# A change to a kernel

A Trainium2 kernel in raw Bass for eight cores. Each change is traced through the code before it is run; then its result is given, and at the end why.

## The inputs

From the reference program:

~~~python
kernel_name = 'mk_prb_d1_jaxref_r4_0fa56d'
~~~

The reference program's inputs, by name, type and shape, before any split over the cores:

~~~text
L0_attn_hidden_states: float32 [1, 2048, 512]
L0_attn_Wq: float32 [512, 512]
L0_attn_Wk: float32 [512, 512]
L0_attn_Wv: float32 [512, 512]
L0_attn_Wo: float32 [512, 512]
L0_attn_Wg1: float32 [16, 512]
L0_attn_Wg2: float32 [512, 16]
L0_attn_o_norm_weight: float32 [16]
L0_ffn_A: float32 [8, 64, 512]
L0_ffn_B: float32 [8, 512, 64]
L0_ffn_Wr: float32 [8, 512]
L0_ffn_br: float32 [8]
~~~

## The kernel

This version passes the check below. Parts that the changes do not touch are left out, as marked.

~~~python
from contextlib import ExitStack
import numpy as np
import concourse.bass as bass
from concourse import mybir
CORES = 8
P = 128
S = 2048
D = 512
NH = 32
HD = 16
HH = HD // 2
CH = 64
NCH = S // CH
TOPK = 4
NE = 8
RANK = 64
KT = D // P
ST = S // P
BW = 512
NB = S // BW
NQ = S // CORES
QT = NQ // P
VW = HD + 1
NPART = 3
SLOTS = 6
KR = SLOTS * HD
PART_ROWS = ((0, 3 * HD), (3 * HD, 5 * HD), (5 * HD, 6 * HD))
RING = 4
HB = 4
NHB = NH // HB
NEG = -1e30
MASK = -float(2 ** 46)
SENT = 3.0e38
HIT = 2.0e38
RMS_EPS = 1e-6
LN_EPS = 1e-5
# ... lines 37 to 39 left out
ALU = mybir.AluOpType
ACT = mybir.ActivationFunctionType
AX = mybir.AxisListType
Q_AT = {"C": 0, "D": CH, "B": 2 * CH, "A": 3 * CH}
KEYS = {"A": (192, 512), "B": (128, 1024), "C": (64, 1536), "D": (0, 2048)}
RUN0 = [("B", i) for i in range(2)] + [("C", i) for i in range(3)]
RUN1 = [("A", 0)] + [("D", i) for i in range(4)]
NP_ = len(RUN0)
assert all(KEYS[q][1] == BW * sum(1 for r in RUN0 + RUN1 if r[0] == q) for q in "ABCD")
def q_range(j):
    if j == 0:
        return 0, 128
    if j < 6:
        return 0, 256
    if j < 9:
        return 0, 192
    if j < 13:
        return 0, 128
    return 64, 128
GROUPS = [[[1, 2], [3, 4]], [[5, 0, 9], [6, 7, 10]], [[8, 11, 12, 13], [14, 15]]]
NG = len(GROUPS)
QUAD = {1: 0, 2: 1, 3: 2, 4: 3, 5: 0, 0: 1, 9: 2, 6: 1, 7: 2, 10: 3, 8: 3, 11: 3, 12: 2, 13: 0, 14: 0, 15: 1}
TILE_AT = {}
WIDTH = []
# ... lines 64 to 71 left out
PV_ORDER = [[j for b in banks for j in b] for banks in GROUPS]
PV_FIRST = {1, 2, 3, 4}
PV_LAST = {14, 15, 12, 11}
V_BANKS = (0, 1, 6)
W_MEAN = (6, 0)
ROW_BANK = 1
TURN_BANK = 6
WARM_UP = 16
UNITS = [(1, g, n) for n in range(3) for g in range(2)] + [(0, 0, 0), (0, 1, 0)] + [(1, g, 3) for g in range(2)]
NU = len(UNITS)
def first_unit(n):
    return UNITS.index((1, 0, n))
FOLDS_BEFORE_V = (1, 2, 4, 4)
DVE_RES = (NU - 2, NU - 1)
DVE_LOW = (NU - 1,)
def unit_width(u):
    return BW if UNITS[u][0] else NQ
def wait(eng, sem, value):
    if value > 0:
        eng.wait_ge(sem, value)
def loop_misc(h):
    uses = []
    if (h + 7) % HB == 0 and 2 <= (h + 7) // HB < NHB:
        uses.append(("gates", (h + 7) // HB))
    if 1 <= h + 1 < NH:
        uses.append(("max", h + 1))
    if h >= HB and h % HB == 0:
        uses.append(("merge", h // HB - 1))
    return uses
MISC_USES = [("low rank", 0), ("logits", 0), ("km turned", 0), ("km ordered", 0), ("gates", 0), ("gates", 1), ("masks", 0),
             ("max", 0)]
for _h in range(NH + 1):
    MISC_USES += loop_misc(_h)
def misc_at(what, i):
    return MISC_USES.index((what, i))
def masks_at(h):
    return misc_at("masks", 0) if h < HB else misc_at("max", h - 2)
def rows_of(h):
    return (h, h + 2) if h and HB <= h + 2 < NH else (h,)
def build(nc, x, xt, xq, wqkv, wlr, wg2, wo, wa, wb, onorm, br, rope, ropeq, krows, cbias, fut, perm, identf, identb, tri,
          own, pick, sel, means, out):
    q_parts = nc.dram_tensor("q_parts", (NPART, NH, HD, NQ), BF16, kind="Internal").ap()
    k_parts = nc.dram_tensor("k_parts", (NPART, NH, HD, S), BF16, kind="Internal").ap()
    m_parts = nc.dram_tensor("m_parts", (NPART, NH, HD, NCH), BF16, kind="Internal").ap()
# ... lines 116 to 118 left out
    with ExitStack() as ctx:
        def sb(name, shape, dt):
            return ctx.enter_context(nc.sbuf_tensor(name, shape, dt))
        def sem(name):
            return ctx.enter_context(nc.semaphore(name))
        ps = ctx.enter_context(nc.psum_tensor("ps", [P, 8, BW], F32))
        ARENA = 15750
        arena = sb("arena", [P, ARENA], F32)
        place = {"A": 0, "B": 0}
        def carve(stage, words):
            at = place[stage]
            place[stage] = at + words
            assert place[stage] <= ARENA, (stage, place)
            return arena[:, at:at + words]
# ... lines 133 to 141 left out
        cbias_sb = sb("cbias_sb", [P, QT, NCH], F32)
# ... lines 143 to 148 left out
        qstack = sb("qstack", [P, NH, NQ], BF16)
        mstack = sb("mstack", [P, NH, NCH], BF16)
# ... lines 151 to 166 left out
        LP = NE + 7
# ... lines 168 to 180 left out
        PROBS = 3
        prob = carve("B", PROBS * 2 * BW).rearrange("p (s c) -> p s c", s=PROBS)
        stage = carve("B", 2 * HB * NQ).rearrange("p (s c) -> p s c", s=2 * HB)
# ... lines 184 to 188 left out
        merged = carve("B", 2 * NQ).rearrange("p (s c) -> p s c", s=2)
        GW = NCH + TOPK
        gate = carve("B", HB * QT * GW).rearrange("p (h t c) -> p h t c", h=HB, t=QT)
# ... lines 192 to 195 left out
        sel_sb = carve("B", 2 * 32).rearrange("p (s k) -> p s k", s=2)
# ... lines 197 to 208 left out
        sq_at = [sq_first[:, NQ * i:NQ * (i + 1)] for i in range(NHB // 2)] + [late[:, NQ * i:NQ * (i + 1)] for i in range(NHB // 2)]
# ... lines 210 to 265 left out
        ld_q = sem("ld_q")
        ld_m = sem("ld_m")
        ld_stack = [sem(f"ld_stack{i}") for i in range(RING)]
        b_init = sem("b_init")
        misc_done = sem("misc_done")
        misc_read = sem("misc_read")
        tk_step = sem("tk_step")
        mk_step = sem("mk_step")
        mask_ready = sem("mask_ready")
        s1_done = sem("s1_done")
        s1_read = sem("s1_read")
        mx_step = sem("mx_step")
        mx_ready = sem("mx_ready")
# ... lines 279 to 297 left out
        sq_done = sem("sq_done")
# ... lines 299 to 316 left out
        def pbank(u, half):
            return ps[:, 2 + (2 * u + half) % 4, 0:unit_width(u)]
        S1 = [ps[:, b, :] for b in range(2)]
        def s2_pair(i):
            b = 2 + 2 * (i % 2)
            return ps[:, b:b + 2, :].rearrange("p b c -> p (b c)")
        PV = ps[:, 6, 0:NQ]
        MISC = ps[:, 7, :]
        MISCB = MISC.bitcast(BF16)
        block = ctx.enter_context(nc.Block())
        def lowest(ops, eng, v):
            wd = unit_width(v)
            eng.wait_ge(mid_done, v + 1)
            wait(eng, lo_done, v)
            ops.tensor_tensor(parts[:, v % 4, :, 2, 0:wd], rot[:, v % 4, :, 0:wd], parts[:, v % 4, :, 1, 0:wd],
                              ALU.subtract).then_inc(lo_done, 1)
        def residual(ops, eng, v):
            w, g, n = UNITS[v]
            wd = unit_width(v)
            eng.wait_ge(hi_done, v + 1)
            wait(eng, ks_done, sum(1 for i in UNITS[:v + 1] if i[0]))
            wait(eng, res_done, v)
            ops.tensor_tensor(rot[:, v % 4, :, 0:wd], rot[:, v % 4, :, 0:wd], parts[:, v % 4, :, 0, 0:wd],
                              ALU.subtract).then_inc(res_done, 1)
        def masked(ops, eng, bt):
            eng.wait_ge(tk_step, 3 * bt + 3)
            mq = maskq[:, HB * bt:HB * bt + HB, :, :]
            ops.tensor_scalar(mq, ghit[:, :, :, 0:NCH], HIT, MASK, ALU.is_lt, ALU.mult).then_inc(mk_step, 1)
            eng.wait_ge(mk_step, bt + 1)
            ops.tensor_tensor(mq, mq, fut_sb[:].unsqueeze(1).broadcast_to((P, HB, QT, NCH)), ALU.add).then_inc(mask_ready, 1)
        @block.sync
        def _(sp):
            def load_x(b):
                sp.dma_start(x_sb, xr[:, 4 * b:4 * b + 4, :]).then_inc(ld_x[b], 16)
            def load_xt(b):
                sp.wait_ge(x_split, KT * b)
                sp.dma_start(xt_sb, xt[:, :, b * BW:(b + 1) * BW]).then_inc(ld_xt, 16)
            def load_rope(n):
                sp.dma_start(cs[:, n % 2], rope[:, :, n * BW:(n + 1) * BW]).then_inc(ld_rope[n % 2], 16)
# ... lines 356 to 365 left out
            def load_queries_side():
                sp.dma_start(wq_sb, wqkv[0]).then_inc(ld_wq, 16)
                sp.dma_start(csq, ropeq).then_inc(ld_ropeq, 16)
                sp.dma_start(wlr_sb, wlr).then_inc(ld_small, 16)
                sp.dma_start(br_sb, br.partition_broadcast(P)).then_inc(ld_small, 16)
                sp.dma_start(perm_sb[0:NCH, :], perm).then_inc(ld_small, 16)
                sp.dma_start(wg2_sb[0:HD, :], wg2).then_inc(ld_gate, 16)
# ... lines 373 to 376 left out
            def load_parts(dst, src, done):
                for a, (r0, r1) in enumerate(PART_ROWS):
                    n = (r1 - r0) // HD
                    sp.dma_start(dst[r0:r1], src[a].unsqueeze(1).broadcast_to((HD, n) + tuple(src.shape[2:]))).then_inc(done, 16)
            def load_stack(h):
                load_parts(kstack[:, h % RING, :], k_parts[:, h], ld_stack[h % RING])
            def store_parts(u):
                w, g, n = UNITS[u]
                sp.wait_ge(lo_done, u + 1)
                wd = unit_width(u)
                dst = (q_parts, k_parts)[w]
                for half in range(2):
                    sp.dma_start(
                        dst[:, 16 * g:16 * g + 16].rearrange("a h (d two) c -> two (h d) a c", two=2)
                        [half][:, :, n * BW:n * BW + wd],
                        parts[:, u % 4, half, :, 0:wd]).then_inc(st_part[u % 4], 16)
# ... lines 393 to 452 left out
        def _(pe):
            def keep_busy(n):
                pe.wait_ge(mean_set, 1)
                for _ in range(n):
                    pe.matmul(ps[:, 5, 0:P], mean_sb, mean_sb, start=True, stop=True)
            def weight_mean(i):
                if i == 1:
                    pe.wait_ge(ld_wv, 16)
                for k in range(KT):
                    if i == 0:
                        pe.wait_ge(ld_wk[k], 16)
                    mm = pe.matmul(ps[:, W_MEAN[i], :], mean_sb, raw[:, i, k, :], start=(k == 0), stop=(k == KT - 1))
                mm.then_inc(w_mean, 1)
            def spread(n):
                if n == 0:
                    pe.wait_ge(ld_id, 16)
                pe.wait_ge(ln_inv, n + 1)
                wait(pe, v_read, (0, 4, 8, 8)[n])
                for t in range(4):
                    mm = pe.matmul(ps[:, ROW_BANK, t * P:(t + 1) * P], rstd[:, n, t:t + 1].broadcast_to((P, P)), idf[:],
                                   start=True, stop=True)
                mm.then_inc(spread_done, 1)
            def turn_queries():
                pe.wait_ge(xq_ready, 1)
                for k in range(KT):
                    for t in range(QT):
                        mm = pe.transpose(ps[:, TURN_BANK + k // 2, (k % 2) * NQ + t * P:(k % 2) * NQ + (t + 1) * P],
                                          x_sb[:, t, k * P:(k + 1) * P], idf[:])
                mm.then_inc(tp_done, 1)
            def project_first(u):
                for k in range(KT):
                    pe.wait_ge(wl_done, k + 1)
                    pe.wait_ge(x_split, k + 1)
                    for half in range(2):
                        m = 2 * UNITS[u][1] + half
                        for a, b in ((wh, xh), (wl, xh), (wh, xl)):
                            mm = pe.matmul(pbank(u, half), a[:, 0, k, m * P:(m + 1) * P], b[:, 0, k, :],
                                           start=(k == 0 and a is wh and b is xh), stop=(k == KT - 1 and b is xl))
                mm.then_inc(proj_done, 1)
# ... lines 492 to 505 left out
            def project_queries(u):
                pe.wait_ge(ld_wq, 16)
                pe.wait_ge(xnq_ready, 1)
                wait(pe, proj_read, u - 1)
                for half in range(2):
                    m = 2 * UNITS[u][1] + half
                    for k in range(KT):
                        mm = pe.matmul(pbank(u, half), wq_sb[:, k, m * P:(m + 1) * P], xnq[:, k, :],
                                       start=(k == 0), stop=(k == KT - 1))
                mm.then_inc(proj_done, 1)
            def v_tile(t):
# ... lines 517 to 521 left out
                if t == V_BANKS.index(TURN_BANK):
                    pe.wait_ge(xnq_ready, 1)
                wait(pe, v_read, t + 1 - len(V_BANKS))
                for k in range(KT):
                    for a, b in ((xh, wh), (xh, wl), (xl, wh)):
                        mm = pe.matmul(ps[:, V_BANKS[t % len(V_BANKS)], :], a[:, n % 2, k, at:at + P], b[:, 1, k, :],
                                       start=(k == 0 and a is xh and b is wh), stop=(k == KT - 1 and a is xl))
                mm.then_inc(v_done, 1)
            def misc_free(what, i):
                wait(pe, misc_read, misc_at(what, i))
            def low_rank():
                pe.wait_ge(ld_small, 48)
                for k in range(KT):
                    mm = pe.matmul(MISC[0:24, 0:NQ], wlr_sb[:, k, :], xnq[:, k, :], start=(k == 0), stop=(k == KT - 1))
                mm.then_inc(misc_done, 1)
            def turn_logits():
                misc_free("logits", 0)
                for t in range(QT):
                    mm = pe.transpose(MISC[:, 24 * t:24 * t + 24], lr[0:24, t * P:(t + 1) * P], idf[0:24, 0:24])
                mm.then_inc(misc_done, 1)
            def gates(bt):
                misc_free("gates", bt)
                pe.wait_ge(ld_m, 96)
                for r in range(HB):
                    for t in range(QT):
                        h, at = HB * bt + r, (QT * r + t) * NCH
                        mm = pe.matmul(MISC[:, at:at + NCH], qstack[0:KR, h, t * P:(t + 1) * P], mstack[0:KR, h, :],
                                       start=True, stop=True)
                mm.then_inc(misc_done, 1)
            def first_masks():
                pe.wait_ge(mask_ready, 1)
                misc_free("masks", 0)
                for h in range(HB):
                    for t in range(QT):
                        at = (QT * h + t) * P
                        mm = pe.transpose(MISCB[KR:P, at:at + P], maskq[:, h, t, :], idb[:], tile_position=(0, KR))
                mm.then_inc(misc_done, 1)
            def max_rows(h):
                heads = rows_of(h)
                pe.wait_ge(mask_ready, heads[-1] // HB + 1)
                pe.wait_ge(mx_ready, h + 1)
                misc_free("max", h)
                for n, i in enumerate(heads):
                    for t in range(QT):
                        at = (QT * n + t) * P
                        mm = pe.transpose(MISCB[KR:P, at:at + P], maskq[:, i, t, :], idb[:], tile_position=(0, KR))
                mm.then_inc(misc_done, 1)
            def merge(bt):
                pe.wait_ge(pv_read, HB * (bt + 1))
                misc_free("merge", bt)
                for r in range(HB):
                    mm = pe.matmul(MISC[32 * r:32 * r + 32, 0:NQ], sel_sb[:, bt % 2, :], stage[:, (HB * bt + r) % (2 * HB), :],
                                   start=True, stop=True, tile_position=(0, 32 * r))
                mm.then_inc(misc_done, 1)
            def piece(h, n):
                i = NP_ * h + n
                wait(pe, s1_read, i - 1)
                if n == 0:
                    pe.wait_ge(misc_read, masks_at(h) + 1)
                    pe.wait_ge(ld_stack[h % RING], 48 * (h // RING + 1))
                    if h == 0:
                        pe.wait_ge(ld_rows, 16)
                for quad in range(4):
                    q, r = (RUN0, RUN1)[quad // 2][n]
                    at, o = 32 * quad, S1[i % 2][32 * quad:32 * quad + 32, :]
                    key, q0 = KEYS[q][0] + BW * r, Q_AT[q] + 32 * (quad % 2)
                    mm = pe.matmul(o, qstack[0:P - 1, h, q0:q0 + 32], kstack[0:P - 1, h % RING, key:key + BW],
                                   start=True, stop=(r > 0), tile_position=(0, at))
                for quad in range(4):
                    at, o = 32 * quad, S1[i % 2][32 * quad:32 * quad + 32, :]
                    if (RUN0, RUN1)[quad // 2][n][1] == 0:
                        mm = pe.matmul(o[:, 0:CH], idb[:, at:at + 32], tri_sb[:], start=False, stop=True, tile_position=(0, at))
                mm.then_inc(s1_done, 1)
            def scores(h, g):
                i = NG * h + g
                wait(pe, exp_done, i - 1)
                if i == 1:
                    pe.wait_ge(e_read, QT)
                if g == 0:
                    pe.wait_ge(misc_read, misc_at("max", h) + 1)
                dst = s2_pair(i)
                for j in PV_ORDER[g]:
                    at, (q0, q1) = TILE_AT[j][1], q_range(j)
                    mm = pe.matmul(dst[:, at:at + q1 - q0], kstack[:, h % RING, j * P:(j + 1) * P], qstack[:, h, q0:q1],
                                   start=True, stop=(j > 1))
                    if j <= 1:
                        mm = pe.matmul(dst[:, at + P * j:at + P * j + P], idb[:], own_sb[:, j, :], start=False, stop=True)
                mm.then_inc(s2_done, 1)
            def values(h, g):
                i = NG * h + g
                pe.wait_ge(exp_done, i + 1)
                if g == 0:
                    wait(pe, pv_read, h)
                for j in PV_ORDER[g]:
                    at, (q0, q1), r = TILE_AT[j][1], q_range(j), QUAD[j]
                    mm = pe.matmul(PV[32 * r:32 * r + VW, q0:q1], v4[:, h, j, :], prob[:, i % PROBS, at:at + q1 - q0],
                                   start=(j in PV_FIRST), stop=(j in PV_LAST), tile_position=(0, 32 * r))
                mm.then_inc(pv_done, 1)
            def turn_means():
                pe.wait_ge(ks_done, 8)
                misc_free("km turned", 0)
                for i in range(4):
                    mm = pe.transpose(MISC[0:NCH, i * P:(i + 1) * P], ksum[:, i, :], idf[:])
                mm.then_inc(misc_done, 1)
            def order_means():
                misc_free("km ordered", 0)
                for i in range(4):
                    mm = pe.matmul(MISC[:, i * NCH:(i + 1) * NCH], kmT[0:NCH, i * P:(i + 1) * P], perm_sb[0:NCH, :],
                                   start=True, stop=True)
                mm.then_inc(misc_done, 1)
            def turn_weights():
                pe.wait_ge(ew_wide, 1)
                for j in range(KT):
                    for t in range(QT):
                        mm = pe.transpose(ps[:, 4 + j // 2, (j % 2) * NQ + t * P:(j % 2) * NQ + (t + 1) * P],
                                          ewx[:, t, 2 * j:2 * j + 2, :].rearrange("p e r -> p (e r)"), idf[:])
                    mm.then_inc(ewb_done, 1)
            def gate_factor():
                pe.wait_ge(proj_read, NU)
                pe.wait_ge(ld_gate, 32)
                for j in range(KT):
                    pe.matmul(ps[:, 2 + j // 2, (j % 2) * NQ:(j % 2 + 1) * NQ], wg2_sb[0:HD, j * P:(j + 1) * P], lr[0:HD, :],
                              start=True, stop=True).then_inc(g_done, 1)
# ... lines 645 to 682 left out
            def expert(m):
                if m == 0:
                    pe.wait_ge(sig_done, 2)
                    pe.wait_ge(wa_split, 1)
                    pe.wait_ge(xn_split, 1)
                for k in range(KT):
                    for a, b in ((wah, xnh), (wal, xnh), (wah, xnl)):
                        mm = pe.matmul(ps[:, 2 + m // 2, (m % 2) * NQ:(m % 2 + 1) * NQ], a[:, k, m * P:(m + 1) * P],
                                       b[:, k, :], start=(k == 0 and a is wah and b is xnh), stop=(k == KT - 1 and b is xnl))
                mm.then_inc(h_done, 1)
            def expert_output(t, k):
                if t == 0 and k == 0:
                    pe.wait_ge(ewb_read, 2)
                    pe.wait_ge(ld_wb, 16)
                pe.wait_ge(hm_done, k // 2 + 1)
                mm = pe.matmul(ps[:, 4 + t, :], hm[:, k, t * P:(t + 1) * P], wb_sb[:, k, :], start=(k == 0), stop=(k == KT - 1))
                if k == KT - 1:
                    mm.then_inc(e_done, 1)
            expert(0)
            expert(1)
            pe.wait_ge(ld_q, 96)
            pe.wait_ge(ld_const, 16 * 6)
            gates(0)
            expert(2)
            gates(1)
            expert(3)
            expert_output(0, 0)
            expert_output(0, 1)
            first_masks()
            expert_output(1, 0)
            pe.wait_ge(v_read, ST)
# ... lines 714 to 729 left out
            def mean_squares(batches):
                pe.wait_ge(sq_done, max(batches) + 1)
                for bt in batches:
                    r = 32 * (bt // 2)
                    mm = pe.matmul(ps[r:r + 32, 1, 0:NQ], means_sb[:, bt % 2, :], sq_at[bt], start=(bt % 2 == 0),
                                   stop=(bt % 2 == 1), tile_position=(0, r))
                mm.then_inc(ms_done, 1)
            def turn_squares(i):
                pe.wait_ge(ms_read, i + 1)
                rows = 32 * (KT - 1 + i)
                for t in range(QT):
                    mm = pe.transpose(ps[:, i, NQ + t * P:NQ + t * P + rows], ms_sb[0:rows, t * P:(t + 1) * P],
                                      idf[0:rows, 0:rows])
                mm.then_inc(ms_turned, 1)
            def widen(j):
                pe.wait_ge(norm_done, 1 if j < KT - 1 else 2)
                if j == 2:
                    pe.wait_ge(exp_done, NG * NH)
                for t in range(QT):
                    mm = pe.matmul(ps[:, 2 + j, t * P:(t + 1) * P],
                                   wide[:, t, P * j:P * j + P], idf[:], start=True, stop=True)
                mm.then_inc(wide_done, 1)
            def output(j):
                pe.wait_ge(wo_split, 1)
                pe.wait_ge(z_split, j + 1)
                for t in range(QT):
                    for a, b in ((zh, woh), (zh, wol), (zl, woh)):
                        mm = pe.matmul(ps[:, 6 * t, :], a[:, j, t * P:(t + 1) * P], b[:, j, :], start=(j == 0 and a is zh and b is woh),
                                       stop=(j == KT - 1 and a is zl))
                    if j == KT - 1:
                        mm.then_inc(o_done, 1)
            for h in range(NH + 1):
                uses = loop_misc(h)
                if h < NH:
                    scores(h, 0)
                for what, i in uses:
                    if what == "gates":
                        gates(i)
                if h + 2 < NH:
                    piece(h + 2, 0)
                if h >= 1:
                    values(h - 1, 1)
                if h + 2 < NH:
                    piece(h + 2, 1)
                if h >= 1:
                    values(h - 1, 2)
                if h < NH:
                    scores(h, 1)
                    scores(h, 2)
                if h + 2 < NH:
                    piece(h + 2, 2)
                for what, i in uses:
                    if what == "max":
                        max_rows(i)
                if h + 2 < NH:
                    piece(h + 2, 3)
                if h == NH - 2:
                    pe.wait_ge(s1_read, NP_ * NH)
                    mean_squares([0, 2, 4, 6, 1, 3, 5])
                if h == NH - 1:
                    turn_squares(0)
                if h < NH:
                    values(h, 0)
                if h + 2 < NH:
                    piece(h + 2, 4)
                for what, i in uses:
                    if what == "merge":
                        merge(i)
                if h == HB - 1:
                    pe.wait_ge(ld_b, 16 * 4)
            mean_squares([NHB - 1])
            for j in range(KT - 1):
                widen(j)
            turn_squares(1)
# ... lines 804 to 808 left out
        def _(act):
            def deviations(n):
                act.wait_ge(ln_step, 3 * n + 3)
                nc.scalar.activation(rstd[:, n, :], rstd[:, n, :], ACT.Sqrt).then_inc(ln_sqrt, 1)
            def token_high(b, k):
                if b == 0:
                    act.wait_ge(ld_xt0[k], 16)
                else:
                    act.wait_ge(ld_xt, 16 * b)
                if b > 1 and k == 0:
                    act.wait_ge(v_done, 4 * (b - 1))
                nc.scalar.copy(xh[:, b % 2, k, :], xt_sb[:, k, :]).then_inc(xh_done, 1)
            def weight_high(k):
                act.wait_ge(w_centred, k + 1)
                nc.scalar.copy(wh[:, 0, k, :], raw[:, 0, k, :]).then_inc(wh_done, 1)
            def query_rows():
                act.wait_ge(tp_done, 1)
                turned = ps[:, TURN_BANK:TURN_BANK + 2, :].rearrange("p b (k c) -> p (b k) c", c=NQ)
                nc.scalar.copy(xnq[:, :, 0:CH], turned[:, :, CH:2 * CH])
                nc.scalar.copy(xnq[:, :, CH:2 * CH], turned[:, :, 0:CH])
                nc.scalar.copy(xnq[:, :, 2 * CH:NQ], turned[:, :, 2 * CH:NQ]).then_inc(xnq_ready, 1)
            def v_copy(t):
                if t == 0:
                    act.wait_ge(ones_set, 1)
                if t % 4 == 0:
                    act.wait_ge(ln_inv, t // 4 + 1)
                act.wait_ge(v_done, t + 1)
                nc.scalar.activation(v4[:, :, t, 0:HD], ps[:, V_BANKS[t % len(V_BANKS)], :].rearrange("p (h d) -> p h d", h=NH),
                                     ACT.Copy, scale=rstd[:, t // 4, t % 4:t % 4 + 1]).then_inc(v_read, 1)
            def high(u):
                wd = unit_width(u)
                act.wait_ge(rot_done, u + 1)
                if u >= 4:
                    act.wait_ge(st_part[u % 4], 32 * (u // 4))
                nc.scalar.copy(parts[:, u % 4, :, 0, 0:wd], rot[:, u % 4, :, 0:wd]).then_inc(hi_done, 1)
            def middle(u):
                wd = unit_width(u)
                act.wait_ge(res_done, u + 1)
                nc.scalar.copy(parts[:, u % 4, :, 1, 0:wd], rot[:, u % 4, :, 0:wd]).then_inc(mid_done, 1)
# ... lines 848 to 922 left out
            def first_mask_rows():
                act.wait_ge(misc_done, misc_at("masks", 0) + 1)
                nc.scalar.copy(qstack[KR:P, 0:HB, :].rearrange("p h c -> p (h c)"), MISCB[KR:P, :]).then_inc(misc_read, 1)
            def max_rows(h):
                act.wait_ge(misc_done, misc_at("max", h) + 1)
                heads = rows_of(h)
                nc.scalar.copy(qstack[KR:P, h:heads[-1] + 1:2, :],
                               MISCB[KR:P, 0:NQ * len(heads)].rearrange("p (h c) -> p h c", c=NQ)).then_inc(misc_read, 1)
            def hidden(i):
                act.wait_ge(h_done, 2 * i + 2)
                act.wait_ge(lo_done, NU)
                nc.scalar.copy(hm[:, 2 * i:2 * i + 2, :].rearrange("p k c -> p (k c)"), ps[:, 2 + i, :]).then_inc(h_read, 1)
            def expert_sums(t):
                act.wait_ge(e_done, t + 1)
                nc.scalar.copy(esum[:, t, :], ps[:, 4 + t, :]).then_inc(e_read, 1)
            hidden(0)
            hidden(1)
# ... lines 940 to 943 left out
            def exponential(h, g):
                i = NG * h + g
                act.wait_ge(s2_done, i + 1)
                wait(act, pv_done, i - PROBS + 1)
                nc.scalar.activation(prob[:, i % PROBS, 0:WIDTH[g]], s2_pair(i)[:, 0:WIDTH[g]], ACT.Exp,
                                     scale=float(HD) ** -0.5).then_inc(exp_done, 1)
            def evacuate(h):
                act.wait_ge(pv_done, NG * (h + 1))
                if h >= 2 * HB:
                    act.wait_ge(misc_done, misc_at("merge", h // HB - 2) + 1)
                nc.scalar.copy(stage[:, h % (2 * HB), :], PV).then_inc(pv_read, 1)
            def merged_rows(bt):
                act.wait_ge(misc_done, misc_at("merge", bt) + 1)
                nc.scalar.activation(sq_at[bt], MISC[:, 0:NQ], ACT.Square).then_inc(sq_done, 1)
                wait(act, u_done, bt - 1)
                nc.scalar.copy(merged[:, bt % 2, :], MISC[:, 0:NQ]).then_inc(misc_read, 1)
            def roots(i):
                act.wait_ge(ms_turned, i + 1)
                quarters = slice(0, KT - 1) if i == 0 else slice(KT - 1, KT)
                turned = ps[:, i, NQ:2 * NQ].rearrange("p (t j n) -> p t j n", t=QT, n=32)
                nc.scalar.activation(norm.rearrange("p t (j n) -> p t j n", j=KT)[:, :, quarters, :],
                                     turned[:, :, quarters, 0:2 * HB], ACT.Sqrt).then_inc(sqrt_done, 1)
            for h in range(NH + 1):
                uses = loop_misc(h)
                if h < NH:
                    exponential(h, 0)
                if 1 <= h < NH - 2:
                    evacuate(h - 1)
                if h == NH:
                    roots(0)
                if h < NH:
                    exponential(h, 1)
                for what, i in uses:
                    if what == "max":
                        max_rows(i)
                if h < NH:
                    exponential(h, 2)
                for what, i in uses:
                    if what == "merge":
                        merged_rows(i)
            def output_high(j):
                act.wait_ge(z_done, j + 1)
                nc.scalar.copy(zh[:, j, :], z[:, j, :]).then_inc(z_high, 1)
            act.wait_ge(ms_done, 2)
            nc.scalar.copy(ms_sb[32 * (KT - 1):P, :], ps[32 * (KT - 1):P, 1, 0:NQ]).then_inc(ms_read, 1)
            output_high(0)
            roots(1)
# ... lines 991 to 994 left out
        def _(dve):
            def centre(k):
                dve.wait_ge(w_mean, 1)
                nc.vector.tensor_tensor(raw[:, 0, k, :], raw[:, 0, k, :], ps[:, W_MEAN[0], :], ALU.subtract).then_inc(w_centred, 1)
            def centre_pair(i):
                dve.wait_ge(w_mean, 2)
                nc.vector.tensor_tensor(raw[:, 1, 2 * i:2 * i + 2, :], raw[:, 1, 2 * i:2 * i + 2, :],
                                        ps[:, W_MEAN[1], :].unsqueeze(1).broadcast_to((P, 2, D)), ALU.subtract).then_inc(w_centred, 1)
            def statistics(n):
                dve.wait_ge(ld_x[n], 16)
                for t in range(4):
                    cp = nc.vector.bn_stats(stats[:, t, :], x_sb[:, t, :])
                cp.then_inc(ln_step, 1)
                dve.wait_ge(ln_step, 3 * n + 1)
                for t in range(4):
                    cp = nc.vector.bn_aggr(mv[:, t, :], stats[:, t, :])
                cp.then_inc(ln_step, 1)
                dve.wait_ge(ln_step, 3 * n + 2)
                nc.vector.tensor_scalar(rstd[:, n, :], mv[:, :, 1], LN_EPS, None, ALU.add).then_inc(ln_step, 1)
            def inverse_deviations(n):
                dve.wait_ge(ln_sqrt, n + 1)
                nc.vector.reciprocal(rstd[:, n, :], rstd[:, n, :]).then_inc(ln_inv, 1)
            def normalise_queries():
                dve.wait_ge(ln_inv, 1)
                for t in range(QT):
                    cp = nc.vector.tensor_scalar(x_sb[:, t, :], x_sb[:, t, :], mv[:, t, 0:1], rstd[:, 0, t:t + 1],
                                                 ALU.subtract, ALU.mult)
                cp.then_inc(xq_ready, 1)
            def fold(n):
                dve.wait_ge(ld_rope[n % 2], 16 * (n // 2 + 1))
                dve.wait_ge(spread_done, n + 1)
                nc.vector.tensor_tensor(cs[:, n % 2], cs[:, n % 2], ps[:, ROW_BANK, :].unsqueeze(1).broadcast_to((P, 2, BW)),
                                        ALU.mult).then_inc(folded, 1)
# ... lines 1028 to 1043 left out
            def route_weight():
                dve.wait_ge(rt_exp, 1)
                nc.vector.tensor_reduce(lsum, lexp, AX.X, ALU.add).then_inc(rt_step, 1)
                dve.wait_ge(rt_step, 4)
                nc.vector.tensor_scalar(lsum, lsum, float(RANK), None, ALU.mult).then_inc(rt_step, 1)
                dve.wait_ge(rt_step, 5)
                nc.vector.reciprocal(lsum, lsum).then_inc(rt_step, 1)
                dve.wait_ge(rt_step, 6)
                nc.vector.scalar_tensor_tensor(out=ew[:], in0=lghit[:, :, 0:NE], scalar=HIT,
                                               in1=lsum.unsqueeze(2).broadcast_to((P, QT, NE)),
                                               op0=ALU.is_equal, op1=ALU.mult).then_inc(rt_step, 1)
            def weight_low(k):
                dve.wait_ge(wh_done, k + 1)
                nc.vector.tensor_tensor(wl[:, 0, k, :], raw[:, 0, k, :], wh[:, 0, k, :].bitcast(F32), ALU.subtract).then_inc(wl_done, 1)
            def token_low(b, k):
                n = KT * b + k
                dve.wait_ge(xh_done, n + 1)
                nc.vector.tensor_tensor(xl[:, b % 2, k, :], xt_sb[:, k, :], xh[:, b % 2, k, :].bitcast(F32),
                                        ALU.subtract).then_inc(x_split, 1)
# ... lines 1063 to 1079 left out
            def key_sums(v):
                w, g, n = UNITS[v]
                dve.wait_ge(rot_done, v + 1)
                nc.vector.tensor_reduce(ksum[:, 2 * g:2 * g + 2, 8 * n:8 * n + 8],
                                        rot[:, v % 4].rearrange("p a (c k) -> p a c k", k=CH), AX.X,
                                        ALU.add).then_inc(ks_done, 1)
# ... lines 1086 to 1137 left out
            dve.wait_ge(lo_done, NU - 3)
            nc.vector.tensor_copy(ewx, ew[:].unsqueeze(3).broadcast_to((P, QT, NE, RANK))).then_inc(ew_wide, 1)
            dve.wait_ge(misc_done, misc_at("km ordered", 0) + 1)
            nc.vector.tensor_scalar(kmean[:], MISC[:, 0:4 * NCH].rearrange("p (i c) -> p i c", i=4), 1.0 / CH, None,
                                    ALU.mult).then_inc(misc_read, 1)
            dve.wait_ge(misc_read, misc_at("km ordered", 0) + 1)
            nc.vector.tensor_copy(kmp[:, :, 0, :], kmean[:]).then_inc(km_step, 1)
            dve.wait_ge(km_step, 1)
# ... lines 1146 to 1154 left out
            nc.vector.tensor_tensor(xnl, xnq[:], xnh.bitcast(F32), ALU.subtract).then_inc(xn_split, 1)
            dve.wait_ge(lo_done, NU)
            dve.sem_inc(b_init, 1)
            nc.vector.memset(gate[:, :, :, NCH:GW], SENT)
            dve.wait_ge(ld_const, 16 * 6)
            def biased(bt):
                at = misc_at("gates", bt)
                dve.wait_ge(misc_done, at + 1)
                wait(dve, tk_step, 3 * bt)
                nc.vector.tensor_tensor(gate[:, :, :, 0:NCH], MISC[:, 0:HB * QT * NCH].rearrange("p (h t c) -> p h t c", h=HB, t=QT),
                                        cbias_sb[:].unsqueeze(1).broadcast_to((P, HB, QT, NCH)), ALU.add).then_inc(misc_read, 1)
            def largest(bt, r):
                if r == 0:
                    dve.wait_ge(misc_read, misc_at("gates", bt) + 1)
                for t in range(QT):
                    cp = nc.vector.max(top8[:, r, t, :], gate[:, r, t, 0:NCH])
                if r == HB - 1:
                    cp.then_inc(tk_step, 1)
            def chosen(bt, r):
                if r == 0:
                    dve.wait_ge(tk_step, 3 * bt + 1)
                    nc.vector.memset(top8[:, :, :, TOPK:8], SENT).then_inc(tk_step, 1)
                    dve.wait_ge(tk_step, 3 * bt + 2)
                    wait(dve, mk_step, bt)
                for t in range(QT):
                    cp = nc.vector.match_replace(ghit[:, r, t, :], top8[:, r, t, :], gate[:, r, t, :], HIT)
                if r == HB - 1:
                    cp.then_inc(tk_step, 1)
            def piece(h, n):
                i = NP_ * h + n
                dve.wait_ge(s1_done, i + 1)
                nc.vector.tensor_reduce(mxp[:, h % 2, n:n + 1], S1[i % 2], AX.X, ALU.max).then_inc(s1_read, 1)
            def maxima_own(h):
                dve.wait_ge(s1_read, NP_ * (h + 1))
                nc.vector.tensor_tensor(mxs, mxp[:, h % 2, :].unsqueeze(1).broadcast_to((P, QT, NP_)), pick_sb[:],
                                        ALU.add).then_inc(mx_step, 1)
            def maxima(h):
                dve.wait_ge(mx_step, h + 1)
                dve.wait_ge(misc_done, masks_at(h) + 1)
                nc.vector.tensor_reduce(maskq[:, h, :, NCH - 1:NCH], mxs, AX.X, ALU.max).then_inc(mx_ready, 1)
            for bt in range(2):
                biased(bt)
# ... lines 1197 to 1209 left out
            def inverse(i):
                dve.wait_ge(sqrt_done, i + 1)
                at = slice(0, 8 * (KT - 1)) if i == 0 else slice(8 * (KT - 1), NH)
                nc.vector.reciprocal(norm[:, :, at], norm[:, :, at]).then_inc(norm_step, 1)
                dve.wait_ge(norm_step, i + 1)
                n = at.stop - at.start
                nc.vector.tensor_copy(wide[:, :, HD * at.start:HD * at.stop].rearrange("p t (n d) -> p t n d", d=HD),
                                      norm[:, :, at].unsqueeze(3).broadcast_to((P, QT, n, HD))).then_inc(norm_done, 1)
            def normed(j):
                dve.wait_ge(wide_done, j + 1)
                dve.wait_ge(u_done, 2 * j + 2)
                nc.vector.tensor_tensor(z[:, j, :], ps[:, 2 + j, 0:NQ], u_sb[:, j, :], ALU.mult).then_inc(z_done, 1)
            def evacuate(h):
                dve.wait_ge(pv_done, NG * (h + 1))
                dve.wait_ge(misc_done, misc_at("merge", h // HB - 2) + 1)
                nc.vector.tensor_copy(stage[:, h % (2 * HB), :], PV).then_inc(pv_read, 1)
            for h in range(NH + 1):
                if h + 2 < NH:
                    piece(h + 2, 0)
                if h + 1 < NH:
                    maxima_own(h + 1)
# ... lines 1231 to 1253 left out
            def output_low(j):
                dve.wait_ge(z_high, j + 1)
                nc.vector.tensor_tensor(zl[:, j, :], z[:, j, :], zh[:, j, :].bitcast(F32), ALU.subtract).then_inc(z_split, 1)
# ... lines 1257 to 1271 left out
        def _(pool):
# ... lines 1273 to 1281 left out
            def rotation_sums(u):
                wd = unit_width(u)
                pool.wait_ge(proj_read, u + 1)
                wait(pool, lo_done, u - 3)
                pr = prod[:, u % 2, :, 0:wd]
                nc.gpsimd.tensor_tensor(rot[:, u % 4, 0, 0:wd], pr[:, 0], pr[:, 1], ALU.subtract)
                nc.gpsimd.tensor_tensor(rot[:, u % 4, 1, 0:wd], pr[:, 2], pr[:, 3], ALU.add).then_inc(rot_done, 1)
# ... lines 1289 to 1304 left out
            lowest(nc.gpsimd, pool, 8)
            pool.wait_ge(wa_high, 1)
            nc.gpsimd.tensor_tensor(wal, wa_sb, wah.bitcast(F32), ALU.subtract).then_inc(wa_split, 1)
            def weigh(i):
                pool.wait_ge(h_read, i + 1)
                pool.wait_ge(ewb_read, i + 1)
                nc.gpsimd.tensor_tensor(hm[:, 2 * i:2 * i + 2, :].rearrange("p k c -> p (k c)"),
                                        hm[:, 2 * i:2 * i + 2, :].rearrange("p k c -> p (k c)"),
                                        ewb[:, 2 * i:2 * i + 2, :].rearrange("p k c -> p (k c)"), ALU.mult).then_inc(hm_done, 1)
            weigh(0)
            weigh(1)
            pool.wait_ge(ld_const, 16 * 6)
            masked(nc.gpsimd, pool, 1)
            pool.wait_ge(ld_res, 16)
            pool.wait_ge(e_read, QT)
            nc.gpsimd.tensor_tensor(xres, xres, esum, ALU.add).then_inc(res_ready, 1)
            def gated(bt):
                e, j = bt % 2, bt // 2
                if bt == 0:
                    pool.wait_ge(sig_done, 2)
                    pool.wait_ge(ld_b, 16 * 4)
                pool.wait_ge(misc_read, misc_at("merge", bt) + 1)
                nc.gpsimd.tensor_tensor(merged[:, e, :], merged[:, e, :], onorm_sb[:, e:e + 1].broadcast_to((P, NQ)),
                                        ALU.mult).then_inc(u_step, 1)
                pool.wait_ge(u_step, bt + j + 1)
                if e == 0:
                    nc.gpsimd.tensor_tensor(u_sb[:, j, :], merged[:, e, :], sig[:, j, :], ALU.mult).then_inc(u_done, 1)
                else:
                    nc.gpsimd.tensor_tensor(merged[:, e, :], merged[:, e, :], sig[:, j, :], ALU.mult).then_inc(u_step, 1)
                    pool.wait_ge(u_step, bt + j + 2)
                    nc.gpsimd.tensor_tensor(u_sb[:, j, :], u_sb[:, j, :], merged[:, e, :], ALU.add).then_inc(u_done, 1)
            for bt in range(2, NHB):
                masked(nc.gpsimd, pool, bt)
                if bt >= 3:
                    gated(bt - 3)
                if bt == 2:
                    pool.wait_ge(ld_b, 16 * 4)
                    pool.wait_ge(v_done, ST)
                    nc.gpsimd.tensor_copy(woh, wo_sb).then_inc(wo_high, 1)
                    pool.wait_ge(wo_high, 1)
                    nc.gpsimd.tensor_tensor(wol, wo_sb, woh.bitcast(F32), ALU.subtract).then_inc(wo_split, 1)
            for bt in range(NHB - 3, NHB):
                gated(bt)
def kernel(L0_attn_hidden_states, L0_attn_Wq, L0_attn_Wk, L0_attn_Wv, L0_attn_Wo, L0_attn_Wg1, L0_attn_Wg2,
# ... lines 1349 to 1353 left out
    def tiled(w):
        return np.ascontiguousarray(w.reshape(KT, P, -1).transpose(1, 0, 2))
# ... lines 1356 to 1361 left out
    after = np.arange(CH)[None, :] > np.arange(CH)[:, None]
    tri = np.tile(np.where(after, MASK, 0.0), (2, 1)).astype(bf)
# ... lines 1364 to 1391 left out
    def rotation(chunks):
        pos = (np.asarray(chunks)[:, None] * CH + np.arange(CH)).reshape(-1).astype(np.float32)
        ang = pos[None, :] * inv[:, None]
        return np.tile(np.stack([np.cos(ang), np.sin(ang)], axis=1), (16, 1, 1)).astype(np.float32)
# ... lines 1396 to 1400 left out
        gates = [n for n in range(NCH) if n != d] + [d]
# ... lines 1402 to 1416 left out
    args = [nc.dram_tensor(n, maps[0][n].shape, mybir.dt.from_np(maps[0][n].dtype), kind="ExternalInput").ap() for n in names]
    out = nc.dram_tensor("out", (NQ, D), F32, kind="ExternalOutput").ap()
# ... lines 1419 to 1425 left out
~~~

## The check

Each version is built for the chip and then run in the instruction-level simulator with its race detector on. The run must end, and the outputs must be finite and agree with the reference within bounds. A version can fail by a data race, a semaphore race, a deadlock, NaN or inf, wrong values, a read of memory that it has not written, or a refusal by the build. The simulator fills memory that was never written with NaN and refuses most reads of bytes that still belong to an earlier tile.

## Change 1, to the kernel above

~~~diff
--- before.py
+++ after.py
@@ -89,21 +89,30 @@
 def wait(eng, sem, value):
     if value > 0:
         eng.wait_ge(sem, value)
-def loop_misc(h):
-    uses = []
-    if (h + 7) % HB == 0 and 2 <= (h + 7) // HB < NHB:
-        uses.append(("gates", (h + 7) // HB))
-    if 1 <= h + 1 < NH:
-        uses.append(("max", h + 1))
-    if h >= HB and h % HB == 0:
-        uses.append(("merge", h // HB - 1))
-    return uses
+def merge_after(h):
+    if h in (NH - HB, NH):
+        return h // HB - 1
+    if HB < h < NH - HB and h % HB == 2:
+        return h // HB - 1
+    return None
+MERGE_AT = {merge_after(h): h for h in range(NH + 1) if merge_after(h) is not None}
+assert sorted(MERGE_AT) == list(range(NHB))
+def gates_at(h):
+    bt = (h + 7) // HB
+    return bt if (h + 7) % HB == 0 and 2 <= bt < NHB else None
 MISC_USES = [("low rank", 0), ("logits", 0), ("km turned", 0), ("km ordered", 0), ("gates", 0), ("gates", 1), ("masks", 0),
              ("max", 0)]
+MISC_USES += [("max", _h) for _h in range(1, NH)]
+SIDE_USES = []
 for _h in range(NH + 1):
-    MISC_USES += loop_misc(_h)
+    if gates_at(_h) is not None:
+        SIDE_USES.append(("gates", gates_at(_h)))
+    if merge_after(_h) is not None:
+        SIDE_USES.append(("merge", merge_after(_h)))
 def misc_at(what, i):
     return MISC_USES.index((what, i))
+def side_at(what, i):
+    return SIDE_USES.index((what, i))
 def masks_at(h):
     return misc_at("masks", 0) if h < HB else misc_at("max", h - 2)
 def rows_of(h):
@@ -269,6 +278,8 @@
         b_init = sem("b_init")
         misc_done = sem("misc_done")
         misc_read = sem("misc_read")
+        side_done = sem("side_done")
+        side_read = sem("side_read")
         tk_step = sem("tk_step")
         mk_step = sem("mk_step")
         mask_ready = sem("mask_ready")
@@ -323,6 +334,7 @@
         PV = ps[:, 6, 0:NQ]
         MISC = ps[:, 7, :]
         MISCB = MISC.bitcast(BF16)
+        SIDE = ps[:, 7, NQ:2 * NQ]
         block = ctx.enter_context(nc.Block())
         def lowest(ops, eng, v):
             wd = unit_width(v)
@@ -539,15 +551,23 @@
                 for t in range(QT):
                     mm = pe.transpose(MISC[:, 24 * t:24 * t + 24], lr[0:24, t * P:(t + 1) * P], idf[0:24, 0:24])
                 mm.then_inc(misc_done, 1)
-            def gates(bt):
-                misc_free("gates", bt)
-                pe.wait_ge(ld_m, 96)
+            def gate_products(dst, bt):
                 for r in range(HB):
                     for t in range(QT):
                         h, at = HB * bt + r, (QT * r + t) * NCH
-                        mm = pe.matmul(MISC[:, at:at + NCH], qstack[0:KR, h, t * P:(t + 1) * P], mstack[0:KR, h, :],
+                        mm = pe.matmul(dst[:, at:at + NCH], qstack[0:KR, h, t * P:(t + 1) * P], mstack[0:KR, h, :],
                                        start=True, stop=True)
-                mm.then_inc(misc_done, 1)
+                return mm
+            def first_gates(bt):
+                misc_free("gates", bt)
+                pe.wait_ge(ld_m, 96)
+                gate_products(MISC, bt).then_inc(misc_done, 1)
+            def side_free(what, i):
+                pe.wait_ge(misc_read, misc_at("masks", 0) + 1)
+                wait(pe, side_read, side_at(what, i))
+            def gates(bt):
+                side_free("gates", bt)
+                gate_products(SIDE, bt).then_inc(side_done, 1)
             def first_masks():
                 pe.wait_ge(mask_ready, 1)
                 misc_free("masks", 0)
@@ -568,11 +588,11 @@
                 mm.then_inc(misc_done, 1)
             def merge(bt):
                 pe.wait_ge(pv_read, HB * (bt + 1))
-                misc_free("merge", bt)
+                side_free("merge", bt)
                 for r in range(HB):
-                    mm = pe.matmul(MISC[32 * r:32 * r + 32, 0:NQ], sel_sb[:, bt % 2, :], stage[:, (HB * bt + r) % (2 * HB), :],
+                    mm = pe.matmul(SIDE[32 * r:32 * r + 32, :], sel_sb[:, bt % 2, :], stage[:, (HB * bt + r) % (2 * HB), :],
                                    start=True, stop=True, tile_position=(0, 32 * r))
-                mm.then_inc(misc_done, 1)
+                mm.then_inc(side_done, 1)
             def piece(h, n):
                 i = NP_ * h + n
                 wait(pe, s1_read, i - 1)
@@ -702,9 +722,9 @@
             expert(1)
             pe.wait_ge(ld_q, 96)
             pe.wait_ge(ld_const, 16 * 6)
-            gates(0)
+            first_gates(0)
             expert(2)
-            gates(1)
+            first_gates(1)
             expert(3)
             expert_output(0, 0)
             expert_output(0, 1)
@@ -759,12 +779,10 @@
                     if j == KT - 1:
                         mm.then_inc(o_done, 1)
             for h in range(NH + 1):
-                uses = loop_misc(h)
                 if h < NH:
                     scores(h, 0)
-                for what, i in uses:
-                    if what == "gates":
-                        gates(i)
+                if gates_at(h) is not None:
+                    gates(gates_at(h))
                 if h + 2 < NH:
                     piece(h + 2, 0)
                 if h >= 1:
@@ -778,9 +796,8 @@
                     scores(h, 2)
                 if h + 2 < NH:
                     piece(h + 2, 2)
-                for what, i in uses:
-                    if what == "max":
-                        max_rows(i)
+                if h + 1 < NH:
+                    max_rows(h + 1)
                 if h + 2 < NH:
                     piece(h + 2, 3)
                 if h == NH - 2:
@@ -792,9 +809,8 @@
                     values(h, 0)
                 if h + 2 < NH:
                     piece(h + 2, 4)
-                for what, i in uses:
-                    if what == "merge":
-                        merge(i)
+                if merge_after(h) is not None:
+                    merge(merge_after(h))
                 if h == HB - 1:
                     pe.wait_ge(ld_b, 16 * 4)
             mean_squares([NHB - 1])
@@ -950,13 +966,13 @@
             def evacuate(h):
                 act.wait_ge(pv_done, NG * (h + 1))
                 if h >= 2 * HB:
-                    act.wait_ge(misc_done, misc_at("merge", h // HB - 2) + 1)
+                    act.wait_ge(side_done, side_at("merge", h // HB - 2) + 1)
                 nc.scalar.copy(stage[:, h % (2 * HB), :], PV).then_inc(pv_read, 1)
             def merged_rows(bt):
-                act.wait_ge(misc_done, misc_at("merge", bt) + 1)
-                nc.scalar.activation(sq_at[bt], MISC[:, 0:NQ], ACT.Square).then_inc(sq_done, 1)
+                act.wait_ge(side_done, side_at("merge", bt) + 1)
+                nc.scalar.activation(sq_at[bt], SIDE, ACT.Square).then_inc(sq_done, 1)
                 wait(act, u_done, bt - 1)
-                nc.scalar.copy(merged[:, bt % 2, :], MISC[:, 0:NQ]).then_inc(misc_read, 1)
+                nc.scalar.copy(merged[:, bt % 2, :], SIDE).then_inc(side_read, 1)
             def roots(i):
                 act.wait_ge(ms_turned, i + 1)
                 quarters = slice(0, KT - 1) if i == 0 else slice(KT - 1, KT)
@@ -964,23 +980,21 @@
                 nc.scalar.activation(norm.rearrange("p t (j n) -> p t j n", j=KT)[:, :, quarters, :],
                                      turned[:, :, quarters, 0:2 * HB], ACT.Sqrt).then_inc(sqrt_done, 1)
             for h in range(NH + 1):
-                uses = loop_misc(h)
                 if h < NH:
                     exponential(h, 0)
+                if h and merge_after(h - 1) is not None:
+                    merged_rows(merge_after(h - 1))
                 if 1 <= h < NH - 2:
                     evacuate(h - 1)
                 if h == NH:
                     roots(0)
                 if h < NH:
                     exponential(h, 1)
-                for what, i in uses:
-                    if what == "max":
-                        max_rows(i)
+                if h + 1 < NH:
+                    max_rows(h + 1)
                 if h < NH:
                     exponential(h, 2)
-                for what, i in uses:
-                    if what == "merge":
-                        merged_rows(i)
+            merged_rows(NHB - 1)
             def output_high(j):
                 act.wait_ge(z_done, j + 1)
                 nc.scalar.copy(zh[:, j, :], z[:, j, :]).then_inc(z_high, 1)
@@ -1158,14 +1172,16 @@
             nc.vector.memset(gate[:, :, :, NCH:GW], SENT)
             dve.wait_ge(ld_const, 16 * 6)
             def biased(bt):
-                at = misc_at("gates", bt)
-                dve.wait_ge(misc_done, at + 1)
+                done, read, src = (misc_done, misc_read, MISC) if bt < 2 else (side_done, side_read, SIDE)
+                dve.wait_ge(done, (misc_at if bt < 2 else side_at)("gates", bt) + 1)
                 wait(dve, tk_step, 3 * bt)
-                nc.vector.tensor_tensor(gate[:, :, :, 0:NCH], MISC[:, 0:HB * QT * NCH].rearrange("p (h t c) -> p h t c", h=HB, t=QT),
-                                        cbias_sb[:].unsqueeze(1).broadcast_to((P, HB, QT, NCH)), ALU.add).then_inc(misc_read, 1)
+                nc.vector.tensor_tensor(gate[:, :, :, 0:NCH], src[:, 0:HB * QT * NCH].rearrange("p (h t c) -> p h t c", h=HB, t=QT),
+                                        cbias_sb[:].unsqueeze(1).broadcast_to((P, HB, QT, NCH)), ALU.add).then_inc(read, 1)
             def largest(bt, r):
-                if r == 0:
+                if r == 0 and bt < 2:
                     dve.wait_ge(misc_read, misc_at("gates", bt) + 1)
+                elif r == 0:
+                    dve.wait_ge(side_read, side_at("gates", bt) + 1)
                 for t in range(QT):
                     cp = nc.vector.max(top8[:, r, t, :], gate[:, r, t, 0:NCH])
                 if r == HB - 1:
@@ -1221,7 +1237,7 @@
                 nc.vector.tensor_tensor(z[:, j, :], ps[:, 2 + j, 0:NQ], u_sb[:, j, :], ALU.mult).then_inc(z_done, 1)
             def evacuate(h):
                 dve.wait_ge(pv_done, NG * (h + 1))
-                dve.wait_ge(misc_done, misc_at("merge", h // HB - 2) + 1)
+                dve.wait_ge(side_done, side_at("merge", h // HB - 2) + 1)
                 nc.vector.tensor_copy(stage[:, h % (2 * HB), :], PV).then_inc(pv_read, 1)
             for h in range(NH + 1):
                 if h + 2 < NH:
@@ -1323,7 +1339,7 @@
                 if bt == 0:
                     pool.wait_ge(sig_done, 2)
                     pool.wait_ge(ld_b, 16 * 4)
-                pool.wait_ge(misc_read, misc_at("merge", bt) + 1)
+                pool.wait_ge(side_read, side_at("merge", bt) + 1)
                 nc.gpsimd.tensor_tensor(merged[:, e, :], merged[:, e, :], onorm_sb[:, e:e + 1].broadcast_to((P, NQ)),
                                         ALU.mult).then_inc(u_step, 1)
                 pool.wait_ge(u_step, bt + j + 1)
~~~

### Trace

1. The hunks in order.
   - `loop_misc` goes. `merge_after`, `MERGE_AT`, `gates_at`, `SIDE_USES` and `side_at` arrive, and `MISC_USES` keeps only max uses after its prefix.
   - New semaphores `side_done` and `side_read`.
   - New view `SIDE = ps[:, 7, NQ:2 * NQ]`: bank 7, fp32 columns 256 to 511.
   - PE: `gate_products`, `first_gates` (MISC, bt 0 and 1), `side_free`, and `gates` into SIDE (bt 2 to 7). `merge` writes SIDE.
   - PE loop: gates, max and merge are called through the new tables.
   - ACT: `evacuate` waits on `side_done`. `merged_rows` reads SIDE and moves to the next trip, after `exponential(h, 0)`, with the last one after the loop.
   - DVE: `biased`, `largest` and `evacuate` select the new counts.
   - Pool: `gated` waits on `side_read`.

2. Schedule of merges. `merge_after` gives 6, 10, 14, 18, 22, 26 for bt 0 to 5, since HB < h < 28 and h % 4 == 2. Then 28 gives 6 and 32 gives 7. The assert holds with eight entries. `gates_at` gives h = 1, 5, 9, 13, 17, 21 for bt 2 to 7. `SIDE_USES` is therefore gates 2, gates 3, merge 0, gates 4, merge 1, and so on, in PE program order.

3. Bytes of the two views. `max_rows` writes at most QT * 2 = 4 blocks of 128 bf16 columns, so 512 bf16 or 1024 bytes: fp32 columns 0 to 255, partitions 96 to 127 (KR = 96). Gates write HB * QT * NCH = 4 * 2 * 32 = 256 fp32 columns of SIDE on all 128 partitions. Merge writes 256 columns as well, one quadrant per r. The bytes are disjoint from `max_rows`. `first_masks` fills all 1024 bf16 columns, which overlaps SIDE, but `side_free` waits `misc_read` for the masks use. No bytes are shared after that.

4. Are the PSUM flags disturbed? Every matmul into bank 7 has `start=True, stop=True`, and transposes overwrite. A start clears bits over the bank but not data, and no group is left open. Values survive.

5. Can the moved `merged_rows` form a cycle? ACT trip 7 waits for merge 0, which PE issues at the end of trip 6 after `pv_read` >= 4, supplied by `evacuate(3)` in ACT trip 4. Middle: merge 3 in trip 18 needs `pv_read` 16, and ACT trip 19 then waits `u_done` 2, which comes from `gated(1)` after `masked(4)`, fed by gates 4 in trip 9. Late: merge 6 in trip 28 needs `pv_read` 28, from `evacuate(27)` in ACT trip 28, before the merge wait of trip 29. `mean_squares` in trip 30 needs `sq_done` 7, met by trip 29's merged rows. Last: merge 7 in trip 32 needs 32 evacuations, and ACT reads it after its loop. No cycle is visible.

6. Stage reuse: `evacuate(8)` rewrites slot 0, and merge 0 read it in trip 6; its wait is `side_at("merge", 0) + 1`. `evacuate(28)` waits for merge 5, which is trip 26. The Pool's wait on `side_read` is the ACT copy into `merged`. These data paths are ordered.

7. Are increments ambiguous? `side_read` rises from DVE for gates and from ACT for merges. PE writes each SIDE use only after `side_free` has counted every earlier read, so the incrementers alternate under PE's control. `misc_read` in the loop rises from ACT only. The counts line up.

8. Bank 7 as a whole. The Trainium skill, on PSUM, says two engines touching one bank × 32-partition quadrant together collide even at disjoint columns, and that guarding must be by bank × quadrant rather than by address. MISC max rows are quadrant 3, and SIDE covers quadrants 0 to 3. So each SIDE access must be ordered with each MISC access on another engine.

9. PE gates in trip h against ACT `max_rows(h)` of trip h-1: `scores(h, 0)` has `pe.wait_ge(misc_read, misc_at("max", h) + 1)` ahead of the gates. At h = 1 that is the read of max 1. This pair is closed.

10. PE merge in trip 6 against ACT `max_rows(7)`, also trip 6. PE issues `max_rows(7)`, `piece(8, 3)`, `values(6, 0)`, `piece(8, 4)` and `merge(0)`. ACT reads `MISCB[KR:P, 0:NQ * len(heads)]` after `misc_done` for max 7. Which wait makes merge 0 follow that read?
    - `side_free("merge", 0)` asks `misc_read` only for the masks use, satisfied long before, and `side_read` 2 from gates 2 and 3.
    - `pv_read` >= 4 was met in trip 4.
    - `piece(8, 3)` and `piece(8, 4)` ask `s1_read` 42 and 43, DVE reductions of pieces of head 8.
    - `values(6, 0)` asks `exp_done` 19, which is `exponential(6, 0)`. The ACT read comes after `exponential(6, 1)`, number 20.
    - `misc_read` for max 7 is first asked by `scores(7, 0)`, after the merge.
    
    DVE's `maxima(8)` waits `misc_done`, not the ACT read. Nothing orders the two. The PE write at r = 3, partitions 96 to 127 of bank 7, can meet the ACT read of partitions 96 to 127 of bank 7. The old `misc_free("merge", bt)` counted that read; its replacement does not.

11. The reverse pair: ACT `merged_rows(0)` in trip 7 reads all of SIDE twice, and PE `max_rows(8)` in trip 7 writes quadrant 3. `misc_free("max", 8)` counts max 7's read, done before `merged_rows(0)`. `scores(7, 2)` has i = 23 and waits `exp_done` 22, which is `exponential(7, 0)`, issued ahead of `merged_rows(0)`. `values(6, 2)` needs `exp_done` 21. `mx_ready` comes from DVE. The printed waits leave this unordered too.

12. DVE `biased(2)` reading SIDE against PE `max_rows(2)` in trip 1: `misc_free` no longer counts the gates read. `mx_ready` might, depending on where DVE places `biased`; that part of the DVE loop is left out. This one stays undecided. Left-out lines could not close step 10, since PE's whole sequence from `max_rows` to merge is printed.

13. How likely is an actual overlap? The ACT read of max 7 may finish during `piece(8, 3)`, `values(6, 0)` and `piece(8, 4)`, so in time they may not meet. The order rests on timing alone, and a detector working by synchronisation and by bank reports it. One that compares only bytes would see disjoint columns.

14. Weighing. Counts, stage slots, values and liveness hold. The first unordered same-bank pair with no dependence on unseen DVE placement is `merge(0)` with ACT `max_rows(7)` in trip 6, followed by `merged_rows(0)` with PE `max_rows(8)`. Forecast: a PSUM bank conflict in bank 7, quadrant 3. The remaining chance of a pass is a check that looks only at bytes.

Verdict before the run: it fails with a data race (chance of passing: 23 in 100).

### Result

The version failed with a data race.

~~~text
PsumBankConflict: PSUM bank conflict (core 0): PE WRITE(ps) and the earlier DVE READ(ps) both use PSUM bank 7, partitions 96-127, and nothing orders them: the earlier instruction is DVE instruction #206 and engine PE is only synchronized with DVE instructions through #205.
Prior Instruction I-4853 : DVE TensorTensor wait:S[tk_step]>=6 out=[dt.float32@arena_set+7680:[[15750, 128], [36, 8], [1, 32]]] in=[dt.float32@ps_set+3840:[[4096, 128], [1, 256]], dt.float32@cbias_sb_set:[[64, 128], [0, 4], [1, 64]]] op=AluOpType.add  update:S[side_read]++1
Current Instruction I-1200 :  PE Matmult wait:S[misc_read]>=9 out=[dt.bfloat16@ps_set+793600:[[8192, 32], [1, 128]]] in=[dt.bfloat16@idb_set:[[128, 128], [1, 128]], dt.bfloat16@maskq_set+128:[[2048, 128], [1, 32]]] start_tensor_calc=True stop_tensor_calc=True is_transpose=True tile_size=(128, 32) tile_position=(0, 96) 
~~~

## Trying a fix

Step 12 left this pair undecided. DVE #206 is `biased(2)`: it reads `SIDE` (ps_set+3840) and increments `side_read`. I-1200 is PE `max_rows(2)`, waiting only `misc_read` 9. Dropping reads from its count set it off. The max and merge writes need waits on the other counter, as steps 10 and 11 show.

~~~diff
--- before.py
+++ after.py
@@ -581,4 +581,6 @@
                 pe.wait_ge(mask_ready, heads[-1] // HB + 1)
                 pe.wait_ge(mx_ready, h + 1)
+                wait(pe, side_read, sum(1 for g in range(h) if gates_at(g) is not None)
+                     + sum(1 for g in range(h - 1) if merge_after(g) is not None))
                 misc_free("max", h)
                 for n, i in enumerate(heads):
@@ -590,4 +592,5 @@
                 pe.wait_ge(pv_read, HB * (bt + 1))
                 side_free("merge", bt)
+                pe.wait_ge(misc_read, misc_at("max", min(MERGE_AT[bt] + 1, NH - 1)) + 1)
                 for r in range(HB):
                     mm = pe.matmul(SIDE[32 * r:32 * r + 32, :], sel_sb[:, bt % 2, :], stage[:, (HB * bt + r) % (2 * HB), :],
~~~

Every PE write in bank 7 now follows all earlier reads there: max rows count the gates of trips up to their own and the merges of earlier trips, merges count the latest max read, and `scores` already covers gates. Later readers inherit the order. The risk is a cycle, but the old shared count held the gates reads too, and `merged_rows` precedes `max_rows` in its ACT trip. An unrelated hidden fault in left-out lines remains possible. Chance of passing: 86 in 100.

The patched version passed the check.

The run confirms that the two waits together end the reported conflict without a deadlock; neither was tested alone, and it was not run on a chip. The patch cures the fault and keeps the two counters and the moved merges, but gives up overlap between reads of one view and `max_rows` or merge writes to the other. The message prints only the `misc_read` wait on I-1200, but "waiting only `misc_read` 9" is false of `max_rows(2)`, which also waits `mask_ready` and `mx_ready`. "As steps 10 and 11 show" claims too much: both steps pass over waits on counts that DVE raises, and DVE's loop is partly left out. The message bears out only the wait in `max_rows`, so whether the wait in `merge` was needed is not shown.

## Why change 1 failed

The rule comes from the message and from the Trainium skill's PSUM page: guard by bank × quadrant, not by address. The original kernel listed gates 2 in `MISC_USES` ahead of max 2, so its count, 10, included that read.

By that page, if the accesses overlap in time a chip raises `PSUM_COLLISION`, and colliding reads mostly return wrong data. Whether they overlap is not run.

The trace in hindsight. The forecast was right. Step 8 decided it with the bank × quadrant rule. Step 12 named the reported pair but left it open because part of the DVE loop is not printed; the message settles it as unordered.

Step 1 is false in that max is called through the new tables: the loops call `max_rows(h + 1)` under `if h + 1 < NH`. Nothing later rests on it.

Step 12 is false in "Left-out lines could not close step 10": `piece(8, 3)` and `piece(8, 4)` wait for `s1_read` 42 and 43, which DVE raises, and DVE's loop is partly left out.

Step 4 is false in "Every matmul into bank 7 has `start=True, stop=True`": `low_rank` accumulates over k in MISC with `start=(k == 0)` and `stop=(k == KT - 1)`. Its group closes before the loop, so the conclusion about the loop's values is unaffected.

Step 14 puts the trip 6 pair, `merge(0)` with ACT `max_rows(7)`, first among pairs independent of unseen lines, an independence not shown for the same reason; the reported pair falls in trip 1. The pairs of steps 10 and 11 are not confirmed by the message. The patched version orders both: `merge(0)` waits for the `misc_read` count of max 7, and `max_rows(8)` waits for `side_read` 3, which includes the read of merge 0.

To carry over. When a change splits one PSUM bank into column ranges with separate semaphore counters, check that every pair of accesses by different engines to the same bank and 32-partition quadrant is ordered, by one wait or a chain of them, including pairs of reads and pairs whose columns are disjoint.
